# Second expert pass: half of the down projection as split float32r products, with new operand buffers and semaphore counts

A Trainium2 kernel in raw Bass, reviewed for correctness before it was run.

## The reference

~~~python
import numpy as np
import jax
import jax.numpy as jnp
def _softmax(x, axis=-1):
    return jax.nn.softmax(x, axis=axis)
def _gelu(x):
    return jax.nn.gelu(x, approximate=True)
def _silu(x):
    return jax.nn.silu(x)
def _sigmoid(x):
    return jax.nn.sigmoid(x)
def _layernorm(x, axis=-1, eps=1e-05):
    m = jnp.mean(x, axis=axis, keepdims=True)
    v = jnp.var(x, axis=axis, keepdims=True)
    return (x - m) / jnp.sqrt(v + eps)
def _scatter_add(tgt, idx, src, axis=0):
    return tgt.at[idx].add(src)
def _segment_sum(src, seg, n):
    return jax.ops.segment_sum(src, seg, n)
kernel_name = 'mk_macaron_d1_jaxref_r4_743593'
def setup_inputs(seed: int=0):
    np.random.seed(seed)
    _w = jnp.asarray
    def _L0_attn_setup():
        import jax, jax.numpy as jnp
        import numpy as np
        B, N, D, H = (4, 1024, 256, 16)
        HD = D // H
        MLP = 4 * D
        def _ln(x, w, b):
            m = x.mean(-1, keepdims=True)
            v = x.var(-1, keepdims=True)
            return (x - m) / jnp.sqrt(v + 1e-05) * w + b
        key = jax.random.key(seed)
        ks = jax.random.split(key, 12)
        s = 1.0 / np.sqrt(D)
        sm = 1.0 / np.sqrt(MLP)
        return {'q_x': jax.random.normal(ks[0], (B, N, D), jnp.float32), 'ln1_w': jnp.ones((D,), jnp.float32), 'ln1_b': jnp.zeros((D,), jnp.float32), 'wq': jax.random.normal(ks[1], (D, D), jnp.float32) * s, 'bq': jnp.zeros((D,), jnp.float32), 'wk': jax.random.normal(ks[2], (D, D), jnp.float32) * s, 'bk': jnp.zeros((D,), jnp.float32), 'wv': jax.random.normal(ks[3], (D, D), jnp.float32) * s, 'bv': jnp.zeros((D,), jnp.float32), 'wo': jax.random.normal(ks[4], (D, D), jnp.float32) * s, 'bo': jnp.zeros((D,), jnp.float32), 'ln2_w': jnp.ones((D,), jnp.float32), 'ln2_b': jnp.zeros((D,), jnp.float32), 'fc_w': jax.random.normal(ks[5], (D, MLP), jnp.float32) * s, 'fc_b': jnp.zeros((MLP,), jnp.float32), 'proj_w': jax.random.normal(ks[6], (MLP, D), jnp.float32) * sm, 'proj_b': jnp.zeros((D,), jnp.float32)}
    _L0_attn_in = _L0_attn_setup()
    def _L0_ffn_setup():
        import jax, jax.numpy as jnp
        import numpy as np
        D_MODEL = 256
        EXPERT_DIM = 1024
        N_EXPERTS = 8
        CAP_FACTOR = 0.5
        key = jax.random.key(seed)
        ks = jax.random.split(key, 7)
        inp = {'input': jax.random.normal(ks[0], (4, 1024, D_MODEL), dtype=jnp.float32), 'w_switch': jax.random.normal(ks[1], (D_MODEL, N_EXPERTS), dtype=jnp.float32) * 0.02, 'b_switch': jnp.zeros((N_EXPERTS,), jnp.float32), 'w1': jax.random.normal(ks[2], (N_EXPERTS, D_MODEL, EXPERT_DIM), dtype=jnp.float32) * 0.02, 'b1': jnp.zeros((N_EXPERTS, EXPERT_DIM), jnp.float32), 'w2': jax.random.normal(ks[3], (N_EXPERTS, EXPERT_DIM, D_MODEL), dtype=jnp.float32) * 0.02, 'b2': jnp.zeros((N_EXPERTS, D_MODEL), jnp.float32)}
        return inp
    _L0_ffn_in = _L0_ffn_setup()
    _d = {'L0_attn_q_x': _L0_attn_in['q_x'], 'L0_attn_ln1_w': _L0_attn_in['ln1_w'], 'L0_attn_ln1_b': _L0_attn_in['ln1_b'], 'L0_attn_wq': _L0_attn_in['wq'], 'L0_attn_bq': _L0_attn_in['bq'], 'L0_attn_wk': _L0_attn_in['wk'], 'L0_attn_bk': _L0_attn_in['bk'], 'L0_attn_wv': _L0_attn_in['wv'], 'L0_attn_bv': _L0_attn_in['bv'], 'L0_attn_wo': _L0_attn_in['wo'], 'L0_attn_bo': _L0_attn_in['bo'], 'L0_attn_ln2_w': _L0_attn_in['ln2_w'], 'L0_attn_ln2_b': _L0_attn_in['ln2_b'], 'L0_attn_fc_w': _L0_attn_in['fc_w'], 'L0_attn_fc_b': _L0_attn_in['fc_b'], 'L0_attn_proj_w': _L0_attn_in['proj_w'], 'L0_attn_proj_b': _L0_attn_in['proj_b'], 'L0_ffn_w_switch': _L0_ffn_in['w_switch'], 'L0_ffn_b_switch': _L0_ffn_in['b_switch'], 'L0_ffn_w1': _L0_ffn_in['w1'], 'L0_ffn_b1': _L0_ffn_in['b1'], 'L0_ffn_w2': _L0_ffn_in['w2'], 'L0_ffn_b2': _L0_ffn_in['b2']}
    _x0 = _d['L0_attn_q_x']
    _d['L0_attn_q_x'] = jax.random.normal(jax.random.fold_in(jax.random.key(seed), 1), (8, 512, 256), dtype=_x0.dtype)
    del _x0
    return _d
def reference(L0_attn_q_x, L0_attn_ln1_w, L0_attn_ln1_b, L0_attn_wq, L0_attn_bq, L0_attn_wk, L0_attn_bk, L0_attn_wv, L0_attn_bv, L0_attn_wo, L0_attn_bo, L0_attn_ln2_w, L0_attn_ln2_b, L0_attn_fc_w, L0_attn_fc_b, L0_attn_proj_w, L0_attn_proj_b, L0_ffn_w_switch, L0_ffn_b_switch, L0_ffn_w1, L0_ffn_b1, L0_ffn_w2, L0_ffn_b2):
    def _L0_attn_ref(q_x, ln1_w, ln1_b, wq, bq, wk, bk, wv, bv, wo, bo, ln2_w, ln2_b, fc_w, fc_b, proj_w, proj_b):
        import jax, jax.numpy as jnp
        import numpy as np
        B, N, D, H = (4, 1024, 256, 16)
        HD = D // H
        MLP = 4 * D
        def _ln(x, w, b):
            m = x.mean(-1, keepdims=True)
            v = x.var(-1, keepdims=True)
            return (x - m) / jnp.sqrt(v + 1e-05) * w + b
        b, n, c = q_x.shape
        xn = _ln(q_x, ln1_w, ln1_b)
        q = (xn @ wq + bq).reshape(b, n, H, HD).transpose(0, 2, 1, 3)
        k = (xn @ wk + bk).reshape(b, n, H, HD).transpose(0, 2, 1, 3)
        v = (xn @ wv + bv).reshape(b, n, H, HD).transpose(0, 2, 1, 3)
        fq = jax.nn.elu(q) + 1.0
        fk = jax.nn.elu(k) + 1.0
        kv = jnp.einsum('bhnd,bhne->bnde', fk, v)
        qkv = jnp.einsum('bhnd,bnde->bhne', fq, kv)
        k_sum = fk.sum(axis=1)
        qk = jnp.einsum('bhnd,bnd->bhn', fq, k_sum)
        attn = qkv / (qk[..., None] + 1e-06)
        attn = attn.transpose(0, 2, 1, 3).reshape(b, n, c)
        attn = attn @ wo + bo
        x = q_x + attn
        h = _ln(x, ln2_w, ln2_b)
        h = jax.nn.gelu(h @ fc_w + fc_b, approximate=False)
        return x + (h @ proj_w + proj_b)
    def _L0_ffn_ref(input, w_switch, b_switch, w1, b1, w2, b2):
        import jax, jax.numpy as jnp
        import numpy as np
        D_MODEL = 256
        EXPERT_DIM = 1024
        N_EXPERTS = 8
        CAP_FACTOR = 0.5
        B, S, D = input.shape
        T = B * S
        E = b_switch.shape[0]
        capacity = int(CAP_FACTOR * T / E)
        x = input.reshape(T, D)
        logits = x @ w_switch + b_switch
        probs = jax.nn.softmax(logits, axis=-1)
        pmax = probs.max(axis=-1)
        routes = probs.argmax(axis=-1)
        oh = (routes[:, None] == jnp.arange(E)[None, :]).astype(jnp.int32)
        pos = (jnp.cumsum(oh, axis=0) * oh).sum(-1) - 1
        keep = pos < capacity
        slot = jnp.where(keep, routes * capacity + pos, E * capacity)
        buf = jnp.zeros((E * capacity + 1, D), x.dtype).at[slot].set(x)
        buf_e = buf[:E * capacity].reshape(E, capacity, D)
        h = jax.nn.relu(jnp.einsum('ecd,edh->ech', buf_e, w1) + b1[:, None, :])
        y = jnp.einsum('ech,ehd->ecd', h, w2) + b2[:, None, :]
        y_flat = jnp.concatenate([y.reshape(E * capacity, D), jnp.zeros((1, D), x.dtype)], axis=0)
        out = jnp.where(keep[:, None], y_flat[slot], x)
        scale = pmax / jax.lax.stop_gradient(pmax)
        out = out * scale[:, None]
        return out.reshape(B, S, D)
    x = L0_attn_q_x
    x = x + 0.5 * _L0_ffn_ref(_layernorm(x, axis=-1), L0_ffn_w_switch, L0_ffn_b_switch, L0_ffn_w1, L0_ffn_b1, L0_ffn_w2, L0_ffn_b2)
    x = x + _L0_attn_ref(_layernorm(x, axis=-1), L0_attn_ln1_w, L0_attn_ln1_b, L0_attn_wq, L0_attn_bq, L0_attn_wk, L0_attn_bk, L0_attn_wv, L0_attn_bv, L0_attn_wo, L0_attn_bo, L0_attn_ln2_w, L0_attn_ln2_b, L0_attn_fc_w, L0_attn_fc_b, L0_attn_proj_w, L0_attn_proj_b)
    x = x + 0.5 * _L0_ffn_ref(_layernorm(x, axis=-1), L0_ffn_w_switch, L0_ffn_b_switch, L0_ffn_w1, L0_ffn_b1, L0_ffn_w2, L0_ffn_b2)
    return x
_drawn_inputs = setup_inputs
def setup_inputs(seed=0):
    import zlib
    import numpy as np
    out = dict(_drawn_inputs(seed))
    spreads = {'L0_attn_ln1_w': (1.0, 0.2),
     'L0_attn_ln1_b': (0.0, 0.391),
     'L0_attn_bq': (0.0, 0.8),
     'L0_attn_bk': (0.0, 0.8),
     'L0_attn_bv': (0.0, 0.384),
     'L0_attn_bo': (0.0, 0.1),
     'L0_attn_ln2_w': (1.0, 0.2),
     'L0_attn_ln2_b': (0.0, 0.1),
     'L0_attn_fc_b': (0.0, 0.1),
     'L0_attn_proj_b': (0.0, 0.1),
     'L0_ffn_b_switch': (0.0, 0.1),
     'L0_ffn_b1': (0.0, 0.304),
     'L0_ffn_b2': (0.0, 0.1)}
    factors = {'L0_attn_wq': 2.758}
    for name, (base, spread) in spreads.items():
        noise = np.random.default_rng([zlib.crc32(name.encode()), seed]).standard_normal(out[name].shape)
        drawn = base * np.exp(spread * noise) if base else spread * noise
        out[name] = jnp.asarray(drawn.astype(out[name].dtype))
    for name, factor in factors.items():
        out[name] = (out[name] * factor).astype(out[name].dtype)
    return out
~~~

## The kernel before

This version passed the check below.

Parts that the change does not touch are left out, as marked.

~~~python
from collections import namedtuple
from contextlib import ExitStack
import concourse.bass as bass
from concourse import mybir
F32 = mybir.dt.float32
F32R = mybir.dt.float32r
BF16 = mybir.dt.bfloat16
I32 = mybir.dt.int32
ALU = mybir.AluOpType
ACT = mybir.ActivationFunctionType
AX = mybir.AxisListType.X
P = 128
GROUP = 4
EPS = 1e-5
ATTN_EPS = 1e-6
CAP_FACTOR = 0.5
ExpertBufs = namedtuple("ExpertBufs", "table slot token scale rows unit stat mean_var rstd xts h fin")
ExpertSems = namedtuple("ExpertSems", "table token rows stat root unit turned xt xtl up relu down fin sent "
                                      "got1 got2 high1 low1")
Experts = namedtuple("Experts", "slots source target first end raw w1s w2s buf sem")
def build(nc, x_in, ln1_w, ln1_b, wq, bq, wk, bk, wv, bv, wo, bo, ln2_w, ln2_b,
          fc_w, fc_b, proj_w, proj_b, w_switch, b_switch, w1, b1, w2, b2, out):
    B, N, D = x_in.shape
    T = B * N
    NT = T // P
    NG = NT // GROUP
    KD = D // P
    HEADS = 16
    HD = D // HEADS
    HID = fc_w.shape[1]
    KM = HID // P
    E = b_switch.shape[0]
    CAP = int(CAP_FACTOR * T / E)
    SLOTS = E * CAP
    ST = CAP // P
    EH = w1.shape[2]
    KE = EH // P
    PAIRS = KE // 2
    GT = GROUP * P
    NOWHERE = 1 << 16
    SETS = P // 8
    BATCH = 4 * GROUP
    BATCHES = NT // BATCH
# ... lines 44 to 46 left out
    table = nc.dram_tensor("table", [SLOTS, 2], F32).ap()
    mid_rows = nc.dram_tensor("mid_rows", [T, D], F32).ap()
    late_rows = nc.dram_tensor("late_rows", [T, D], F32).ap()
    qkv_rows = nc.dram_tensor("qkv_rows", [3, T, D], F32).ap()
    with ExitStack() as ctx:
        def sem(name):
            return ctx.enter_context(nc.semaphore(name))
        def sems(name, n):
            return [sem(f"{name}{i}") for i in range(n)]
        def tile(stack, name, shape, dt=F32):
            return stack.enter_context(nc.sbuf_tensor(name, shape, dt))
        def tiles(stack, name, n, shape, dt=F32):
            return [tile(stack, f"{name}{i}", shape, dt) for i in range(n)]
        def f32(ap):
            return ap.bitcast(F32)
        bank = [ctx.enter_context(nc.psum_tensor(f"bank{i}", [P, 512], F32)) for i in range(8)]
# ... lines 63 to 68 left out
        LATE_FROM = NT - 2 * GROUP
# ... lines 70 to 77 left out
        C_FCB = E * KE
        C_LN = C_FCB + KM
        BO, PB = 0, D
        PROJ, BIASES = 3, 5 + E
# ... lines 82 to 112 left out
        s_aslot = sem("a_slotted")
        s_atab, s_apass, s_amade, s_astored = (
            sem("a_slots_made"), sem("a_pass_factors"), sem("a_passed"), sem("a_stored"))
        s_piece = sems("piece_loaded", 4)
        s_shift, s_shifted = sem("last_row_spread"), sem("qkv_rows_shifted")
        s_whigh = sem("middle_high_made")
        s_wlow = sem("middle_low_made")
        s_bstat, s_broot, s_bturn, s_bfeat = sem("b_stats"), sem("b_roots"), sem("b_turned"), sem("b_features")
        s_blog, s_blge, s_blt = sem("b_logits"), sem("b_logits_out"), sem("b_logits_turned")
        s_bpick, s_bexp, s_bseen, s_bcount = sem("b_picked"), sem("b_exped"), sem("b_seen"), sem("b_counted")
        s_bdisp, s_bident, s_bfac, s_bmade = sem("b_dispatched"), sem("b_numbered"), sem("b_factors"), sem("b_passed")
        s_bsent, s_bstored = sems("b_sent", 2), sems("b_stored", 2)
        s_bplace = sem("b_passed_in_place")
        s_bpos, s_bmark, s_blate, s_bslot = sem("b_places_and_slots"), sem("b_marked"), sem("b_late_factors"), sem("b_slotted")
        one = {f: sem(f"experts_{f}") for f in ("table", "token", "stat", "root", "unit", "turned", "xt", "xtl",
                                                "up", "relu", "down", "fin", "high1", "low1")}
        expert_sems = ExpertSems(
            rows=[sems(f"experts_rows{b}", ST) for b in range(3)], sent=sems("experts_sent", 4),
            got1=sems("experts_got1", PAIRS), got2=sems("experts_got2", PAIRS), **one)
        def weight_buffers(stack, name):
            raw = tile(stack, f"{name}_raw", [P, KD, EH])
            w2s = tiles(stack, f"{name}_w2", 2, [P, KE, D])
            w1s = [tiles(stack, f"{name}_w1{b}", 2, [P, KD, EH], F32R) for b in range(2)]
            return raw, w1s, w2s
        def experts(stack, name, second, slots, source, target):
            raw, w1s, w2s = weight_buffers(stack, name)
            n = f"x{name}"
            table = tile(stack, f"{n}_table", [P, E * ST, 2]) if second else None
            slot = tile(stack, f"{n}_slot", [P, E * ST, 1], I32)[:]
            scale = tile(stack, f"{n}_scale", [P, E * ST, 1])[:]
            buf = ExpertBufs(
                table=table, slot=slot, scale=scale,
                token=tile(stack, f"{n}_token", [P, E * ST], I32),
                rows=tiles(stack, f"{n}_rows", 3, [P, ST, D]),
                unit=tiles(stack, f"{n}_unit", 2, [P, ST, D]),
                stat=tiles(stack, f"{n}_stat", 2, [P, ST, 6]),
                mean_var=tiles(stack, f"{n}_mv", 2, [P, ST, 2]),
                rstd=tiles(stack, f"{n}_rstd", 2, [P, ST]),
                xts=[tiles(stack, f"{n}_xt{b}", 2, [P, KD, CAP], F32R) for b in range(2)],
                h=tiles(stack, f"{n}_h", 4, [P, 2, CAP]),
                fin=tiles(stack, f"{n}_fin", 4, [P, D]))
            return Experts(slots, source, target, second * E, (second + 1) * E, raw, w1s, w2s, buf, expert_sems)
        with ExitStack() as phase:
            x_all = tile(phase, "x_all", [P, NT, D])
            tile(phase, "below_values", [P, 2, SETS, 32])
            xa = experts(phase, "a", 0, None, x_rows, mid_rows)
            small_a = tile(phase, "ra_small", [P, 9, NT])
            mv_a = tile(phase, "ra_mv", [P, NT, 2])
            fold_q = tile(phase, "fold_q", [P, 3, KD, 3])
            bias_q = tile(phase, "bias_q", [3, D])
            bias_q_parts = tiles(phase, "bias_q_part", 2, [3, D], F32R)
            rstd_a = tile(phase, "ra_rstd", [P, NT])
            with ExitStack() as inner:
                piece_raw = tiles(inner, "piece_raw", 2, [P, KM * D])
            xt_a = [rows[:, s].rearrange("p (k t) -> p k t", k=KD) for rows in xa.buf.rows + xa.buf.unit[0:1]
                    for s in range(ST)]
            lgt_a = tiles(phase, "ra_lgt", 2, [P, P])
# ... lines 170 to 178 left out
            PARTS, MARKS = 5, 6
# ... lines 180 to 242 left out
        B_TURN, B_QK, B_V, B_ATT, B_KV, B_UP, B_DOWN = 0, 1, 2, 3, 4, 5, 6
# ... lines 244 to 259 left out
        MID_STEPS = NT + 11
        ATTENTION_OVER = NT + 4
        UP_FROM = 10
        STAGED = NG - 1
# ... lines 264 to 285 left out
        PASSED_IN_STEPS = (NG - 2) * GROUP
        LAST_SENT = PASSED_IN_STEPS - GROUP
        HELPED = 7
# ... lines 289 to 308 left out
        LATE = 6
        LN_OF = {2: 2}
        def ln_column(i, k):
            return cols[:, C_LN + i * KD + k:C_LN + i * KD + k + 1]
        FOLD = 4
        SHIFTED = 3 * KD
# ... lines 315 to 317 left out
            return sum(c[0] <= i for c in chunks)
        def piece_view(i):
            _, n, parts = pieces[i]
            return piece_raw[i % 2][:, 0:n * (parts[-1][1] + parts[-1][2])].rearrange("p (k n) -> p k n", k=n)
        def piece_cut(i, w, k, c, given):
            cut = w[:, k, c:c + D]
            if i == 0 and c == 0:
                return cut.rearrange("p (h d) -> p d h", h=HEADS) if given else cut.rearrange("p (d h) -> p d h", d=HD)
            return cut
        block = ctx.enter_context(nc.Block())
        @block.sync
        def _(sp):
            def load_weights(x, ex, c):
                a, b = c * 2 * P, (c + 1) * 2 * P
                if x > ex.first:
                    sp.wait_ge(ex.sem.low1, (x - 1) * PAIRS + c + 1)
                sp.dma_start(ex.raw[:, :, a:b],
                             w1[x - ex.first, :, a:b].rearrange("(k p) n -> p k n", p=P)).then_inc(ex.sem.got1[c], 16)
                if x >= ex.first + 2:
                    sp.wait_ge(ex.sem.down, (x - 2) * PAIRS + c + 1)
                sp.dma_start(ex.w2s[x % 2][:, 2 * c:2 * c + 2],
                             w2[x - ex.first, a:b].rearrange("(k p) n -> p k n", p=P)).then_inc(ex.sem.got2[c], 16)
            def store_passed(n):
                sp.wait_ge(s_bmade, n + 2)
                sp.dma_start(out_rows[n * P:(n + 2) * P, :].rearrange("(t p) d -> p t d", p=P),
                             pass_b[:, n % GROUP:n % GROUP + 2]).then_inc(s_bstored[n // 2 % 2], 16)
            def store_in_place(n):
                g, first = n // GROUP, n % (2 * GROUP)
                sp.wait_ge(s_bplace, n - PASSED_IN_STEPS + 2)
                sp.dma_start(out_rows[n * P:(n + 2) * P, :].rearrange("(t p) d -> p t d", p=P),
                             x2[:, first:first + 2]).then_inc(s_bstored[n // 2 % 2], 16)
# ... lines 349 to 363 left out
            sp.wait_ge(s_pool_const, 4)
            sp.dma_start(table.rearrange("(p c) r -> p c r", p=P), blank[:]).then_inc(s_blank, 16)
            col_parts = [(b1.rearrange("e (m p) -> (e m) p", p=P), E * KE),
                         (fc_b.rearrange("(m p) -> m p", p=P), KM)]
# ... lines 368 to 387 left out
            def read_table(ex):
                sp.dma_start(ex.buf.table[:], ex.slots.rearrange("(c p) r -> p c r", p=P)).then_inc(ex.sem.table, 16)
            def load_piece(i):
                view = piece_view(i)
# ... lines 392 to 446 left out
            for i in range(4):
                sp.wait_ge(xa.sem.sent[i], 16 * (E * ST // 4))
            sp.wait_ge(xa.sem.down, E * PAIRS)
            sp.wait_ge(s_wlow, len(chunks))
            sp.wait_ge(s_folded, 2)
# ... lines 452 to 485 left out
        def _(pool):
# ... lines 487 to 605 left out
            def roots_z(st, n):
# ... lines 607 to 610 left out
                pool.tensor_tensor(st[:, 8:10], st[:, 8:10], minus_half[:, 0:2], ALU.pow).then_inc(s_rsz, 1)
            def root(st, stat, rs, n):
                pool.wait_ge(stat, 2 * (n + 1))
                pool.tensor_scalar(st[:, 7:8], st[:, 7:8], EPS, None, ALU.add).then_inc(rs, 1)
                pool.wait_ge(rs, 2 * n + 1)
                pool.tensor_tensor(st[:, 8:9], st[:, 7:8], minus_half[:, 0:1], ALU.pow).then_inc(rs, 1)
            def low_hidden(g, m):
                u = g * KM + m
                pool.wait_ge(s_hid, 2 * (u + 1))
                if u >= 3:
                    pool.wait_ge(s_down, u - 2)
                pool.tensor_tensor(hids[1][u % 3][:], hid[u % 2][:], f32(hids[0][u % 3][:]),
                                   ALU.subtract).then_inc(s_hidl, 1)
            for i in range(4):
                pool.wait_ge(xa.sem.sent[i], 16 * (E * ST // 4))
            pool.wait_ge(xa.sem.down, E * PAIRS)
            pool.wait_ge(s_wlow, len(chunks))
            pool.wait_ge(s_folded, 2)
# ... lines 629 to 665 left out
        def _(act):
            def features(n, src):
                act.wait_ge(s_bturn, n + 1)
                if n >= GROUP:
                    act.wait_ge(s_blog, n // GROUP)
                act.copy(feat[n % GROUP][:], src[:, 0:D].rearrange("p (k t) -> p k t", k=KD)).then_inc(s_bfeat, 1)
            def logits_out_b(g, src):
                act.wait_ge(s_blog, g + 1)
                if g >= 1:
                    act.wait_ge(s_blt, g)
                act.copy(lgt_b[:], src[:, 0:P]).then_inc(s_blge, 1)
            def soften(g):
                act.wait_ge(s_bpick, 7 * g + 4)
                if g >= 2:
                    act.wait_ge(s_bdisp, 9 * (g - 2) + 2)
                act.activation(ex_b[g % 2][:], sub_b[g % 2][:], ACT.Exp).then_inc(s_bexp, 1)
            def identify(g):
                if g >= 2:
                    act.wait_ge(s_bsent[g % 2], 64 * (g // 2))
                act.copy(entry_b[g % 2][:, :, 0], row_number[:, g * GROUP:(g + 1) * GROUP]).then_inc(s_bident, 1)
            def high_weights(x, ex, c):
                cut = (slice(None), slice(None), slice(c * 2 * P, (c + 1) * 2 * P))
                act.wait_ge(ex.sem.got1[c], 16 * (x + 1))
                if x >= ex.first + 2:
                    act.wait_ge(ex.sem.up, (x - 2) * PAIRS + c + 1)
                act.copy(ex.w1s[x % 2][0][cut], ex.raw[cut]).then_inc(ex.sem.high1, 1)
            def turn_rows(x, ex):
                src = bank[4][:].rearrange("p (k c) -> p k c", k=KD)
                act.wait_ge(ex.sem.turned, x + 1)
                if x >= ex.first + 2:
                    act.wait_ge(ex.sem.up, (x - 1) * PAIRS)
                act.copy(ex.buf.xts[x % 2][0][:], src).then_inc(ex.sem.xt, 1)
            def relus(x, j, ex):
                u = x * PAIRS + j
                dst = bank[u % 2]
                for i in range(2):
                    m = (x - ex.first) * KE + 2 * j + i
                    bias = cols[:, m:m + 1]
                    if i == 0:
                        act.wait_ge(ex.sem.up, u + 1)
                    if i == 0 and u >= ex.first * PAIRS + 4:
                        act.wait_ge(ex.sem.down, u - 3)
                    act.activation(ex.buf.h[u % 4][:, i], dst[:, i * CAP:(i + 1) * CAP], ACT.Relu,
                                   bias=bias).then_inc(ex.sem.relu, 1)
            def run_experts(ex, between=None):
                turn_rows(ex.first, ex)
                for u in range(ex.first * PAIRS, ex.end * PAIRS + 2):
                    x, j = divmod(u, PAIRS)
                    if x < ex.end:
                        relus(x, j, ex)
                        if j == 2 and x + 1 < ex.end:
                            turn_rows(x + 1, ex)
                    if x + 1 < ex.end:
                        high_weights(x + 1, ex, j)
                    if x < ex.end and between:
                        between(u)
            def turned_rows(n):
                act.wait_ge(s_aturn, n + 1)
                if n >= 8:
                    act.wait_ge(s_alog, n // GROUP - 1)
                act.copy(xt_a[n % 8], bank[n % 3][:, 0:D].rearrange("p (k t) -> p k t", k=KD)).then_inc(s_axt, 1)
            def logits_out(g):
                act.wait_ge(s_alog, g + 1)
                if g >= 2:
                    act.wait_ge(s_alt, g - 1)
                act.copy(lgt_a[g % 2][:], bank[4][:, 0:P]).then_inc(s_alge, 1)
            def soften_a(b):
                these = slice(b * BATCH, (b + 1) * BATCH)
                act.wait_ge(s_apick, 7 * b + 4)
                act.activation(ex_a[:, these], sub_a[:, these], ACT.Exp).then_inc(s_aexp, 1)
            def pass_rows(g):
                for n in range(g * GROUP, (g + 1) * GROUP):
                    if n % BATCH == 0:
                        act.wait_ge(s_apass, 4 * (n // BATCH + 1))
                    act.activation(x_all[:, n], x_all[:, n], ACT.Identity, bias=small_a[:, 7, n:n + 1],
                                   scale=small_a[:, 8, n:n + 1]).then_inc(s_amade, 1)
            act.wait_ge(s_pool_const, 1)
            act.activation(empty_a[:, 0:1], minus_half[:, 0:1], ACT.Exp).then_inc(s_aexp, 1)
# ... lines 744 to 753 left out
            act.wait_ge(s_cols_t, 1)
            act.copy(cols[:], bank[2][:, 0:col_rows]).then_inc(s_cols, 1)
            pass_rows(0)
            soften_a(1)
            for g in range(1, NG):
                pass_rows(g)
            def middle_weights(u):
                if LATE <= u < LATE + len(chunks):
# ... lines 762 to 767 left out
                    if i in LN_OF:
                        act.activation(high, given, ACT.Identity, scale=ln_column(LN_OF[i], k)).then_inc(s_whigh, 1)
                    else:
                        act.copy(high, given).then_inc(s_whigh, 1)
            run_experts(xa, middle_weights)
            def turn_zn(n):
                act.wait_ge(s_znt, n + 1)
                if n >= 2:
                    act.wait_ge(s_vv, n - 1)
                act.copy(xnts[0][n % 2][:], bank[B_TURN][:, 0:D].rearrange("p (k t) -> p k t", k=KD)).then_inc(s_xnh, 1)
            def turn_h(n):
                g, t = divmod(n, GROUP)
# ... lines 780 to 784 left out
            def qkv(n):
                soft = feats[n % 2][:, 0:2 * D]
                act.wait_ge(s_qk, n + 1)
                if n >= 2:
                    act.wait_ge(s_grid[n % 2], 16 * (n // 2))
                act.activation(soft, bank[B_QK][:], ACT.Relu, scale=-1.0).then_inc(s_soft, 1)
                act.wait_ge(s_soft, 2 * n + 1)
                act.activation(soft, soft, ACT.Exp, scale=-1.0).then_inc(s_soft, 1)
                act.wait_ge(s_vv, n + 1)
                act.copy(feats[n % 2][:, 2 * D:3 * D], bank[B_V][:, 0:D]).then_inc(s_val, 1)
            def help_queries(n):
                act.wait_ge(s_grid[n % 2], 16 * (n // 2 + 1))
# ... lines 797 to 800 left out
            def copy_kvt(n):
                act.wait_ge(s_st1, n + 1)
                if n >= 1:
                    act.wait_ge(s_kvturn, n)
                act.copy(kvt[:], bank[B_ATT][:].rearrange("p (i c) -> p i c", i=4)).then_inc(s_kvt, 1)
            def gelus(g, m):
                b, u = B_QK if g == STAGED and m % 2 else B_UP, g * KM + m
# ... lines 808 to 884 left out
        def _(dve):
# ... lines 886 to 932 left out
            def dispatch(g):
# ... lines 934 to 940 left out
                dve.wait_ge(s_bdisp, step + 3)
                dve.tensor_scalar(sm[:, 1], sm[:, 0], float(CAP), float(NOWHERE), ALU.is_gt, ALU.mult).then_inc(s_bdisp, 1)
                dve.scalar_tensor_tensor(out=sm[:, 2], in0=best[:, 1], scalar=float(-CAP), in1=sm[:, 0],
                                         op0=ALU.mult, op1=ALU.add).then_inc(s_bdisp, 1)
# ... lines 945 to 975 left out
            def factors_late(g):
# ... lines 977 to 989 left out
                dve.wait_ge(s_blate, step + 5)
                dve.tensor_tensor(total, factor, parts_b[:, these, 0], ALU.subtract).then_inc(s_blate, 1)
                dve.wait_ge(s_blate, step + 6)
                dve.tensor_copy(parts_b[:, these, 1], total).then_inc(s_blate, 1)
                dve.wait_ge(s_blate, step + 7)
                dve.tensor_tensor(parts_b[:, these, 2], total, parts_b[:, these, 1], ALU.subtract).then_inc(s_blate, 1)
                dve.wait_ge(s_blate, step + 8)
                parts = [P, GROUP, E, 3]
# ... lines 998 to 1009 left out
            def tokens_b():
# ... lines 1011 to 1013 left out
                dve.wait_ge(s_bpos, 5)
                dve.wait_ge(xb.sem.table, 16)
                dve.tensor_tensor(found_b[:, 0], found_b[:, 0], xb.buf.table[:, :, 0], ALU.add).then_inc(s_bpos, 1)
                dve.wait_ge(s_bpos, 6)
                dve.tensor_scalar(xb.buf.token[:], found_b[:, 0], 1.0, 0.0, ALU.subtract, ALU.max).then_inc(xb.sem.token, 1)
            def slots_b():
                factor = bank[B_DOWN + 1][:, 0:E * ST * 3].rearrange("p (c f) -> p c f", f=3)
# ... lines 1021 to 1024 left out
                dve.scalar_tensor_tensor(out=xb.buf.slot[:, :, 0], in0=found_b[:, 0], scalar=-1.0, in1=found_b[:, 1],
                                         op0=ALU.add, op1=ALU.add).then_inc(s_bpos, 1)
                dve.tensor_tensor(xb.buf.scale[:, :, 0], found_b[:, 2], xb.buf.table[:, :, 1], ALU.add).then_inc(s_bpos, 1)
                dve.wait_ge(s_bpos, 10)
            def passed(n):
                g, i = divmod(n, GROUP)
                if i == 0:
                    dve.wait_ge(s_bfac, 4 * (g + 1))
                if n >= GROUP:
                    dve.wait_ge(s_bstored[n // 2 % 2], 16 * (n // GROUP))
                dve.tensor_scalar(pass_b[:, n % GROUP], x2[:, n % (2 * GROUP)], fac_b[g % 2][:, 3, i:i + 1],
                                  fac_b[g % 2][:, 2, i:i + 1], ALU.mult, ALU.add).then_inc(s_bmade, 1)
            def low_weights(x, ex, c):
                high, low = ex.w1s[x % 2]
                cut = (slice(None), slice(None), slice(c * 2 * P, (c + 1) * 2 * P))
                dve.wait_ge(ex.sem.high1, x * PAIRS + c + 1)
                dve.tensor_tensor(low[cut], ex.raw[cut], f32(high[cut]), ALU.subtract).then_inc(ex.sem.low1, 1)
            def norm_rows(x, ex, meanwhile=None):
                buf, unit = ex.buf.rows[x % 3], ex.buf.unit[x % 2]
                st, mv, rs = ex.buf.stat[x % 2], ex.buf.mean_var[x % 2], ex.buf.rstd[x % 2]
                for s in range(ST):
                    dve.wait_ge(ex.sem.rows[x % 3][s], 16 * (x // 3 + 1))
                    dve.bn_stats(st[:, s], buf[:, s]).then_inc(ex.sem.stat, 1)
                    if s == 0 and meanwhile:
                        meanwhile(0, PAIRS // 2)
                for s in range(ST):
                    dve.wait_ge(ex.sem.stat, 2 * ST * x + s + 1)
                    dve.bn_aggr(mv[:, s], st[:, s]).then_inc(ex.sem.stat, 1)
                for s in range(ST):
                    if s == 0:
                        dve.wait_ge(ex.sem.root, 2 * (x + 1))
                    if s == 0 and x >= ex.first + 2:
                        dve.wait_ge(ex.sem.turned, x - 1)
                    dve.tensor_scalar(unit[:, s], buf[:, s], mv[:, s, 0:1], rs[:, s:s + 1], ALU.subtract,
                                      ALU.mult).then_inc(ex.sem.unit, 1)
                if meanwhile:
                    meanwhile(PAIRS // 2, PAIRS)
            def low_rows(x, ex):
                hi, lo = ex.buf.xts[x % 2]
                dve.wait_ge(ex.sem.xt, x + 1)
                dve.tensor_tensor(lo[:], bank[4][:].rearrange("p (k c) -> p k c", k=KD), f32(hi[:]),
                                  ALU.subtract).then_inc(ex.sem.xtl, 1)
            def finish(x, ex):
                dst, buf = bank[2 + x % 2], ex.buf.rows[x % 3]
                for s in range(ST):
                    c = x * ST + s
                    if s == 0:
                        dve.wait_ge(ex.sem.down, (x + 1) * PAIRS)
                    if c >= ex.first * ST + 4:
                        dve.wait_ge(ex.sem.sent[c % 4], 16 * (c // 4))
                    dve.scalar_tensor_tensor(out=ex.buf.fin[c % 4][:], in0=dst[:, s * D:(s + 1) * D],
                                             scalar=ex.buf.scale[:, c - ex.first * ST], in1=buf[:, s], op0=ALU.mult,
                                             op1=ALU.add).then_inc(ex.sem.fin, 1)
            def run_experts(ex, between=None, meanwhile=None):
                if ex.slots is None:
                    dve.wait_ge(s_atab, 3)
                    dve.tensor_scalar(ex.buf.token[:], ex.buf.slot[:, :, 0], T - 1, None, ALU.min).then_inc(ex.sem.token, 1)
                    dve.tensor_reduce(scale_a, found[:, :, 2:PARTS], AX, ALU.add).then_inc(s_atab, 1)
                    middle_biases()
                    dve.wait_ge(s_atab, 4)
                norm_rows(ex.first, ex, meanwhile)
                low_rows(ex.first, ex)
                for u in range(ex.first * PAIRS, ex.end * PAIRS + 2):
                    x, j = divmod(u, PAIRS)
                    if x < ex.end:
                        if j == 0 and x + 1 < ex.end:
                            norm_rows(x + 1, ex)
                        if j == 2 and x + 1 < ex.end:
                            low_rows(x + 1, ex)
                    if u >= ex.first * PAIRS + 2:
                        px, pj = divmod(u - 2, PAIRS)
                        if pj == PAIRS - 1:
                            finish(px, ex)
                    if x + 1 < ex.end:
                        low_weights(x + 1, ex, j)
                    if x < ex.end and between:
                        between(u)
            dve.memset(ones_bf[:], 1.0).then_inc(s_dve_const, 1)
            dve.memset(f32(ones_two[:]), 0.0).then_inc(s_dve_const, 1)
            dve.memset(centred[:], 0.0).then_inc(s_centred, 1)
# ... lines 1105 to 1117 left out
            def choose_a(b):
# ... lines 1119 to 1129 left out
                dve.wait_ge(s_apick, step + 2)
                dve.tensor_reduce(best, lgb_a[:, these], AX, ALU.max).then_inc(s_apick, 1)
                dve.wait_ge(s_apick, step + 3)
                dve.tensor_tensor(sub_a[:, these], lgb_a[:, these], best.unsqueeze(2).broadcast_to(wide),
                                  ALU.subtract).then_inc(s_apick, 1)
                dve.wait_ge(s_apick, step + 4)
                dve.scalar_tensor_tensor(out=mask_a[:, these], in0=sub_a[:, these], scalar=0.0, in1=wins, op0=ALU.is_ge,
                                         op1=ALU.mult).then_inc(s_apick, 1)
                dve.wait_ge(s_apick, step + 5)
                dve.tensor_reduce(first, mask_a[:, these], AX, ALU.max).then_inc(s_apick, 1)
                dve.wait_ge(s_apick, step + 6)
                dve.tensor_tensor(hot_a[:, these], wins, first.unsqueeze(2).broadcast_to(wide),
# ... lines 1142 to 1148 left out
            def factors_a(b):
# ... lines 1150 to 1163 left out
                dve.tensor_tensor(rest_a[:, these], factor_a[:, these], parts_a[:, these, 2],
                                  ALU.subtract).then_inc(s_adisp, 1)
                dve.wait_ge(s_adisp, step + 6)
                dve.tensor_copy(parts_a[:, these, 3], rest_a[:, these]).then_inc(s_adisp, 1)
                dve.wait_ge(s_adisp, step + 7)
                dve.tensor_tensor(parts_a[:, these, 4], rest_a[:, these], parts_a[:, these, 3],
                                  ALU.subtract).then_inc(s_adisp, 1)
                dve.wait_ge(s_adisp, step + 8)
                if b == 0:
# ... lines 1173 to 1190 left out
            def middle_biases():
# ... lines 1192 to 1196 left out
                dve.wait_ge(s_bias_split, 1)
                dve.tensor_tensor(low[:], bias_raw[:], f32(high[:]), ALU.subtract).then_inc(s_bias_split, 1)
                dve.wait_ge(s_bias_split, 2)
                dve.tensor_copy(high_q, by_dim).then_inc(s_bias_split, 1)
                dve.wait_ge(s_bias_split, 3)
                dve.tensor_tensor(low_q, by_dim, f32(high_q), ALU.subtract).then_inc(s_bias_split, 1)
                dve.tensor_copy(bias_q[:], bias_raw[0:3, :]).then_inc(s_bias_split, 1)
            for g in range(NG):
                stats_a(g)
                if g == 0:
                    dve.wait_ge(s_mean, 1)
                    dve.tensor_tensor(centred[:, :, 0:E], switch_w[:], bank[7][:, 0:E].unsqueeze(1).broadcast_to([P, KD, E]),
                                      ALU.subtract).then_inc(s_centred, 1)
                    dve.wait_ge(s_pool_const, 9)
                    dve.tensor_copy(first_wins[:], expert_i[:]).then_inc(s_dve_const, 1)
# ... lines 1212 to 1418 left out
        def _(pe):
            def mm(dst, left, right, start=False, stop=False):
                return pe.matmul(dst, left, right, start=start, stop=stop, skip_group_check=True)
            def product(dst, left, right, first, last):
                (lh, ll), (rh, rl) = left, right
                mm(dst, lh, rh, start=first)
                mm(dst, lh, rl)
                return mm(dst, ll, rh, stop=last)
            def add_bias(dst, rows, first):
                mm(dst, ones_two[:, 0:P], rows, start=first)
            def turn(dst, src, start=True, stop=True):
                return pe.matmul(dst, src, ident[:], is_transpose=True, start=start, stop=stop, skip_group_check=True)
            def turned(n, dst):
# ... lines 1432 to 1444 left out
            def count(g, dst):
# ... lines 1446 to 1451 left out
                pe.wait_ge(s_bseen, 2 * g + 1)
                mm(dst, ones_bf[:], seen_sum[:, g % 2:g % 2 + 1].broadcast_to([P, GROUP, E]), stop=True).then_inc(s_bcount, 1)
            def slot_numbers(g):
                sums = bank[B_DOWN][:, 0:E * ST * 2].rearrange("p (e s f) -> p s e f", s=ST, f=2)
# ... lines 1456 to 1471 left out
            def turn_rows(x, ex):
                dst, unit = bank[4], ex.buf.unit[x % 2]
                pe.wait_ge(ex.sem.unit, ST * (x + 1))
                if x > ex.first:
                    pe.wait_ge(ex.sem.xtl, x)
                for k in range(KD):
                    for s in range(ST):
                        last = turn(dst[:, k * CAP + s * P:k * CAP + (s + 1) * P], unit[:, s, k * P:(k + 1) * P])
                last.then_inc(ex.sem.turned, 1)
            def up(x, j, ex):
                u = x * PAIRS + j
                dst = bank[u % 2]
                hi, lo = ex.w1s[x % 2]
                xh, xl = ex.buf.xts[x % 2]
                if j == 0:
                    pe.wait_ge(ex.sem.xtl, x + 1)
                pe.wait_ge(ex.sem.low1, u + 1)
                if u >= ex.first * PAIRS + 2:
                    pe.wait_ge(ex.sem.relu, 2 * (u - 1))
                for i in range(2):
                    m = 2 * j + i
                    for k in range(KD):
                        last = product(dst[:, i * CAP:(i + 1) * CAP],
                                       (hi[:, k, m * P:(m + 1) * P], lo[:, k, m * P:(m + 1) * P]),
                                       (xh[:, k], xl[:, k]), k == 0, k == KD - 1)
                last.then_inc(ex.sem.up, 1)
            def down(x, j, ex):
                u = x * PAIRS + j
                dst = bank[2 + x % 2]
                h, w = ex.buf.h[u % 4], ex.w2s[x % 2]
                if j == 0:
                    if x >= ex.first + 2:
                        pe.wait_ge(ex.sem.fin, ST * (x - 1))
                    if x == 0:
                        pe.wait_ge(s_bias_rows, 32)
                        pe.wait_ge(s_pool_const, 10)
                        pe.wait_ge(s_dve_const, 6)
                    for s in range(ST):
                        add_bias(dst[:, s * D:(s + 1) * D], bias_rows[:, (2 + x - ex.first) * D:(3 + x - ex.first) * D], s == 0)
                pe.wait_ge(ex.sem.relu, 2 * (u + 1))
                pe.wait_ge(ex.sem.got2[j], 16 * (x + 1))
                for i in range(2):
                    m = 2 * j + i
                    for s in range(ST):
                        last = mm(dst[:, s * D:(s + 1) * D], h[:, i, s * P:(s + 1) * P], w[:, m], stop=m == KE - 1)
                last.then_inc(ex.sem.down, 1)
            def run_experts(ex, between=None):
                turn_rows(ex.first, ex)
                for u in range(ex.first * PAIRS, ex.end * PAIRS + 2):
                    x, j = divmod(u, PAIRS)
                    if x < ex.end:
                        up(x, j, ex)
                        if j == 2 and x + 1 < ex.end:
                            turn_rows(x + 1, ex)
                    if u >= ex.first * PAIRS + 2:
                        px, pj = divmod(u - 2, PAIRS)
                        down(px, pj, ex)
                    if between:
                        between(u)
            def turn_x(n):
                g = n // GROUP
                pe.wait_ge(*((s_x[n], 16) if g == 0 else (s_x[GROUP + g - 1], 16)))
                if n >= 3:
                    pe.wait_ge(s_axt, n - 2)
# ... lines 1536 to 1552 left out
            def count_a(b):
# ... lines 1554 to 1559 left out
                for j in range(BATCH - 1):
                    mm(dst[:, j + 1:], ones_bf[:], hot_a[:, b0 + j:b0 + j + 1].broadcast_to([P, BATCH - 1 - j, E]))
                mm(dst, ones_bf[:], seen_a[:, b:b + 1].broadcast_to([P, BATCH, E]), stop=True).then_inc(s_acount, 1)
            def slot_tokens(b):
                sums = bank[7][:, 0:E * ST * PARTS].rearrange("p (e s f) -> p s e f", s=ST, f=PARTS)
# ... lines 1565 to 1590 left out
            pe.matmul(bank[2][:, 0:col_rows], col_src[:], ident[0:col_rows, 0:col_rows], is_transpose=True,
                      start=True, stop=True).then_inc(s_cols_t, 1)
            slot_tokens(0)
            count_a(1)
# ... lines 1595 to 1797 left out
_INS = ["L0_attn_q_x", "L0_attn_ln1_w", "L0_attn_ln1_b", "L0_attn_wq", "L0_attn_bq", "L0_attn_wk", "L0_attn_bk",
# ... lines 1799 to 1801 left out
_OUTS = [((8, 512, 256), "float32")]
def kernel(**inputs):
# ... lines 1804 to 1809 left out
    for name in _INS:
        a = _np.ascontiguousarray(inputs[name])
        arrays[f"in_{name}_dram"] = a
        args.append(nc.dram_tensor(f"in_{name}_dram", a.shape, _mybir.dt.from_np(a.dtype), kind="ExternalInput").ap())
    for i, (shape, dtype) in enumerate(_OUTS):
        dt = _mybir.dt.from_np(_np.dtype(dtype))
        args.append(nc.dram_tensor(f"out_{i}_dram", shape, dt, kind="ExternalOutput").ap())
# ... lines 1817 to 1820 left out
~~~

## The change

In the second expert pass, the first two of each expert's four hidden pairs now go through the down projection as three float32r matmuls on high and low parts, instead of float32 matmuls. The scalar engine rounds `w2` and the relu output into high parts, and the vector engine subtracts to get the low parts. `parts_made` and `relus_made` give the new running totals of `high1`, `low1` and `relu`, and `hlow` reports each finished low hidden part. The first pass has `split` 0 and keeps its old path.

~~~diff
--- before.py
+++ after.py
@@ -13,12 +13,12 @@
 GROUP = 4
 EPS = 1e-5
 ATTN_EPS = 1e-6
 CAP_FACTOR = 0.5
-ExpertBufs = namedtuple("ExpertBufs", "table slot token scale rows unit stat mean_var rstd xts h fin")
+ExpertBufs = namedtuple("ExpertBufs", "table slot token scale rows unit stat mean_var rstd xts h fin hs")
 ExpertSems = namedtuple("ExpertSems", "table token rows stat root unit turned xt xtl up relu down fin sent "
-                                      "got1 got2 high1 low1")
-Experts = namedtuple("Experts", "slots source target first end raw w1s w2s buf sem")
+                                      "got1 got2 high1 low1 hlow")
+Experts = namedtuple("Experts", "slots source target first end raw w1s w2s buf sem split w2p")
 def build(nc, x_in, ln1_w, ln1_b, wq, bq, wk, bk, wv, bv, wo, bo, ln2_w, ln2_b,
           fc_w, fc_b, proj_w, proj_b, w_switch, b_switch, w1, b1, w2, b2, out):
     B, N, D = x_in.shape
     T = B * N
@@ -124,9 +124,9 @@
         s_bsent, s_bstored = sems("b_sent", 2), sems("b_stored", 2)
         s_bplace = sem("b_passed_in_place")
         s_bpos, s_bmark, s_blate, s_bslot = sem("b_places_and_slots"), sem("b_marked"), sem("b_late_factors"), sem("b_slotted")
         one = {f: sem(f"experts_{f}") for f in ("table", "token", "stat", "root", "unit", "turned", "xt", "xtl",
-                                                "up", "relu", "down", "fin", "high1", "low1")}
+                                                "up", "relu", "down", "fin", "high1", "low1", "hlow")}
         expert_sems = ExpertSems(
             rows=[sems(f"experts_rows{b}", ST) for b in range(3)], sent=sems("experts_sent", 4),
             got1=sems("experts_got1", PAIRS), got2=sems("experts_got2", PAIRS), **one)
         def weight_buffers(stack, name):
@@ -136,8 +136,11 @@
             return raw, w1s, w2s
         def experts(stack, name, second, slots, source, target):
             raw, w1s, w2s = weight_buffers(stack, name)
             n = f"x{name}"
+            split = SPLIT if second else 0
+            w2p = [tiles(stack, f"{name}_w2p{b}", 2, [P, 2 * SPLIT, D], F32R) for b in range(2)] if second else None
+            hs = [tiles(stack, f"{n}_hs{b}", SPLIT, [P, 2, CAP], F32R) for b in range(2)] if second else None
             table = tile(stack, f"{n}_table", [P, E * ST, 2]) if second else None
             slot = tile(stack, f"{n}_slot", [P, E * ST, 1], I32)[:]
             scale = tile(stack, f"{n}_scale", [P, E * ST, 1])[:]
             buf = ExpertBufs(
@@ -149,10 +152,17 @@
                 mean_var=tiles(stack, f"{n}_mv", 2, [P, ST, 2]),
                 rstd=tiles(stack, f"{n}_rstd", 2, [P, ST]),
                 xts=[tiles(stack, f"{n}_xt{b}", 2, [P, KD, CAP], F32R) for b in range(2)],
                 h=tiles(stack, f"{n}_h", 4, [P, 2, CAP]),
-                fin=tiles(stack, f"{n}_fin", 4, [P, D]))
-            return Experts(slots, source, target, second * E, (second + 1) * E, raw, w1s, w2s, buf, expert_sems)
+                fin=tiles(stack, f"{n}_fin", 4, [P, D]), hs=hs)
+            return Experts(slots, source, target, second * E, (second + 1) * E, raw, w1s, w2s, buf, expert_sems, split, w2p)
+        SPLIT = 2
+        def parts_made(x, c, second):
+            return x * PAIRS + max(x - E, 0) * SPLIT + c + (min(c, SPLIT) if x >= E else 0) + 1 + second
+        def relus_made(u, whole):
+            x, j = divmod(u, PAIRS)
+            split = max(x - E, 0) * SPLIT + (min(j + whole, SPLIT) if x >= E else 0)
+            return 2 * (u + 1) + split
         with ExitStack() as phase:
             x_all = tile(phase, "x_all", [P, NT, D])
             tile(phase, "below_values", [P, 2, SETS, 32])
             xa = experts(phase, "a", 0, None, x_rows, mid_rows)
@@ -329,9 +339,9 @@
         def _(sp):
             def load_weights(x, ex, c):
                 a, b = c * 2 * P, (c + 1) * 2 * P
                 if x > ex.first:
-                    sp.wait_ge(ex.sem.low1, (x - 1) * PAIRS + c + 1)
+                    sp.wait_ge(ex.sem.low1, parts_made(x - 1, c, False))
                 sp.dma_start(ex.raw[:, :, a:b],
                              w1[x - ex.first, :, a:b].rearrange("(k p) n -> p k n", p=P)).then_inc(ex.sem.got1[c], 16)
                 if x >= ex.first + 2:
                     sp.wait_ge(ex.sem.down, (x - 2) * PAIRS + c + 1)
@@ -688,8 +698,13 @@
                 act.wait_ge(ex.sem.got1[c], 16 * (x + 1))
                 if x >= ex.first + 2:
                     act.wait_ge(ex.sem.up, (x - 2) * PAIRS + c + 1)
                 act.copy(ex.w1s[x % 2][0][cut], ex.raw[cut]).then_inc(ex.sem.high1, 1)
+                if c < ex.split:
+                    act.wait_ge(ex.sem.got2[c], 16 * (x + 1))
+                    if x >= ex.first + 2:
+                        act.wait_ge(ex.sem.down, (x - 2) * PAIRS + c + 1)
+                    act.copy(ex.w2p[0][x % 2][:, 2 * c:2 * c + 2], ex.w2s[x % 2][:, 2 * c:2 * c + 2]).then_inc(ex.sem.high1, 1)
             def turn_rows(x, ex):
                 src = bank[4][:].rearrange("p (k c) -> p k c", k=KD)
                 act.wait_ge(ex.sem.turned, x + 1)
                 if x >= ex.first + 2:
@@ -706,8 +721,11 @@
                     if i == 0 and u >= ex.first * PAIRS + 4:
                         act.wait_ge(ex.sem.down, u - 3)
                     act.activation(ex.buf.h[u % 4][:, i], dst[:, i * CAP:(i + 1) * CAP], ACT.Relu,
                                    bias=bias).then_inc(ex.sem.relu, 1)
+                if j < ex.split:
+                    act.wait_ge(ex.sem.relu, relus_made(u, False))
+                    act.copy(ex.buf.hs[0][j][:], ex.buf.h[u % 4][:]).then_inc(ex.sem.relu, 1)
             def run_experts(ex, between=None):
                 turn_rows(ex.first, ex)
                 for u in range(ex.first * PAIRS, ex.end * PAIRS + 2):
                     x, j = divmod(u, PAIRS)
@@ -1036,10 +1054,20 @@
                                   fac_b[g % 2][:, 2, i:i + 1], ALU.mult, ALU.add).then_inc(s_bmade, 1)
             def low_weights(x, ex, c):
                 high, low = ex.w1s[x % 2]
                 cut = (slice(None), slice(None), slice(c * 2 * P, (c + 1) * 2 * P))
-                dve.wait_ge(ex.sem.high1, x * PAIRS + c + 1)
+                dve.wait_ge(ex.sem.high1, parts_made(x, c, False))
                 dve.tensor_tensor(low[cut], ex.raw[cut], f32(high[cut]), ALU.subtract).then_inc(ex.sem.low1, 1)
+                if c < ex.split:
+                    pair = slice(2 * c, 2 * c + 2)
+                    dve.wait_ge(ex.sem.high1, parts_made(x, c, True))
+                    dve.tensor_tensor(ex.w2p[1][x % 2][:, pair], ex.w2s[x % 2][:, pair], f32(ex.w2p[0][x % 2][:, pair]),
+                                      ALU.subtract).then_inc(ex.sem.low1, 1)
+            def low_hidden(u, ex):
+                j = u % PAIRS
+                dve.wait_ge(ex.sem.relu, relus_made(u, True))
+                dve.tensor_tensor(ex.buf.hs[1][j][:], ex.buf.h[u % 4][:], f32(ex.buf.hs[0][j][:]),
+                                  ALU.subtract).then_inc(ex.sem.hlow, 1)
             def norm_rows(x, ex, meanwhile=None):
                 buf, unit = ex.buf.rows[x % 3], ex.buf.unit[x % 2]
                 st, mv, rs = ex.buf.stat[x % 2], ex.buf.mean_var[x % 2], ex.buf.rstd[x % 2]
                 for s in range(ST):
@@ -1085,8 +1113,10 @@
                 norm_rows(ex.first, ex, meanwhile)
                 low_rows(ex.first, ex)
                 for u in range(ex.first * PAIRS, ex.end * PAIRS + 2):
                     x, j = divmod(u, PAIRS)
+                    if u > ex.first * PAIRS and (u - 1) // PAIRS < ex.end and (u - 1) % PAIRS < ex.split:
+                        low_hidden(u - 1, ex)
                     if x < ex.end:
                         if j == 0 and x + 1 < ex.end:
                             norm_rows(x + 1, ex)
                         if j == 2 and x + 1 < ex.end:
@@ -1484,11 +1514,11 @@
                 hi, lo = ex.w1s[x % 2]
                 xh, xl = ex.buf.xts[x % 2]
                 if j == 0:
                     pe.wait_ge(ex.sem.xtl, x + 1)
-                pe.wait_ge(ex.sem.low1, u + 1)
+                pe.wait_ge(ex.sem.low1, parts_made(x, j, False))
                 if u >= ex.first * PAIRS + 2:
-                    pe.wait_ge(ex.sem.relu, 2 * (u - 1))
+                    pe.wait_ge(ex.sem.relu, relus_made(u - 2, False))
                 for i in range(2):
                     m = 2 * j + i
                     for k in range(KD):
                         last = product(dst[:, i * CAP:(i + 1) * CAP],
@@ -1507,14 +1537,23 @@
                         pe.wait_ge(s_pool_const, 10)
                         pe.wait_ge(s_dve_const, 6)
                     for s in range(ST):
                         add_bias(dst[:, s * D:(s + 1) * D], bias_rows[:, (2 + x - ex.first) * D:(3 + x - ex.first) * D], s == 0)
-                pe.wait_ge(ex.sem.relu, 2 * (u + 1))
-                pe.wait_ge(ex.sem.got2[j], 16 * (x + 1))
+                if j < ex.split:
+                    pe.wait_ge(ex.sem.low1, parts_made(x, j, True))
+                    pe.wait_ge(ex.sem.hlow, (x - ex.first) * ex.split + j + 1)
+                else:
+                    pe.wait_ge(ex.sem.relu, relus_made(u, True))
+                    pe.wait_ge(ex.sem.got2[j], 16 * (x + 1))
                 for i in range(2):
                     m = 2 * j + i
                     for s in range(ST):
-                        last = mm(dst[:, s * D:(s + 1) * D], h[:, i, s * P:(s + 1) * P], w[:, m], stop=m == KE - 1)
+                        out, rows = dst[:, s * D:(s + 1) * D], slice(s * P, (s + 1) * P)
+                        if j < ex.split:
+                            last = product(out, (ex.buf.hs[0][j][:, i, rows], ex.buf.hs[1][j][:, i, rows]),
+                                           (ex.w2p[0][x % 2][:, m], ex.w2p[1][x % 2][:, m]), False, m == KE - 1)
+                        else:
+                            last = mm(out, h[:, i, rows], w[:, m], stop=m == KE - 1)
                 last.then_inc(ex.sem.down, 1)
             def run_experts(ex, between=None):
                 turn_rows(ex.first, ex)
                 for u in range(ex.first * PAIRS, ex.end * PAIRS + 2):
~~~

## The check

The check is the build for the chip, then a run in the instruction-level simulator with its race detector on. The run must end, and the outputs must be finite and agree with the reference within bounds. The ways it can end:

A. it passes
B. a data race: two accesses to the same memory (SBUF, PSUM or DRAM) that nothing orders, a PSUM bank conflict among them
C. a semaphore race: a wait that different increments can meet, or an increment or clear that is not ordered with a wait and can change what the wait sees
D. deadlock or hang: instructions wait on each other for ever, whether the build finds the cycle, the simulator stops, or the run times out
E. NaN or inf turns up in an output or on the way
F. wrong values: finite, but they differ from the reference by more than the check allows
G. a read of memory that was never written or still holds another tile's data, or an access out of bounds
H. the build refuses the kernel: no space, an operand or instruction that the hardware rules do not allow, or a check of the builder such as low-precision accumulation
I. the chip stops the program with an error

## The review, before the run

Sizes: E=8, PAIRS=4, ST=2, CAP=256, SPLIT=2. The second pass runs x=8..15, u=32..63, on semaphores shared with the first pass.

**Counts on `high1` and `low1`.** After the first pass each stands at 32. Expert 8 makes 33 (w1, c=0), 34 (w2, c=0), 35, 36, 37, 38. `parts_made(8,0,False)` is 33, `(8,0,True)` 34, `(8,1,True)` 36, `(8,2,False)` 37, and `(9,0,False)` 36+2+0+1=39. All match. For x<8 the formula reduces to `x*PAIRS+c+1`. The loader, `low_weights`, `up` and `down` all use it.

**Counts on `relu`.** The base is 64. u=32 makes 66, and its copy 67. u=33 makes 69 and 70, u=34 makes 72, u=35 makes 74, and u=36 makes 76. `relus_made` gives the same values; for u=36 it is 74+2+0. The ACT copy waits for its own two relus with `relus_made(u, False)`, so the same-engine read after write is closed.

**`hlow`.** The vector engine raises it once per (x, j<2), in order. `down` waits for `(x - ex.first) * ex.split + j + 1`. The first pass never raises it.

**Reuse of `hs` and `h`.** Both return at u+4. ACT waits `down, u-3`, so `down(u-4)` is finished. That step waited on `hlow`, hence on DVE's read and ACT's copy. `hs[1]` is written only after `relus_made(u, True)`, which follows that same ACT wait.

**Reuse of `w2p` and `w2s`.** ACT waits `down, (x-2)*PAIRS+c+1` before refilling `w2p[0][x%2]`; DVE follows through `high1`. The DMA into `w2s` waits on the same `down`. `down` waits on `low1` at `parts_made(x, j, True)`, so ACT's and DVE's new reads of `w2s` are covered.

**Cycles.** `down(x,j)` sits in PE slot (x,j+2) and needs DVE's `low_hidden` from slot (x,j+1). That needs ACT's relus in slot (x,j). ACT's `high_weights(x+1,j)` in slot (x,j) needs `got2` for x+1, hence `down(x-1,j)`, an earlier PE slot. DVE's `low_weights(x+1,j)` needs that same ACT slot. No edge points forward. The last `low_hidden` runs at u=62, inside the loop.

**`got2`.** The cumulative 16*(x+1) is right. The overlap of successive loads on one counter already existed for the PE wait.

**PSUM.** `add_bias` still opens the bank; `product` gets `first=False`, and `last` carries the increment. The PSUM page of the Trainium skill says a matmul without the first flag adds where bits are set, and the bias has set them.

**Operands and numerics.** The high parts come from an ACT copy into F32R and the low parts from a DVE subtract into F32R, as w1 already does. Shapes agree: [P,2,D] and [P,2,CAP]. m reaches only 3 in `[P, 2*SPLIT, D]`. The dropped low-by-low term is tiny, and no routing follows this pass.

**Names.** `SPLIT` is bound before `experts` is called. The tuple fields match the constructor order. `out` is local to `down`.

**Least trust: allocation in the second pass.** `w2p` adds 4×4 KiB and `hs` 4×2 KiB, so 24 KiB per partition, on an expert set of about 86 KiB. The SBUF page of the Trainium skill leaves about 208 KiB usable. The middle phase's tiles are not shown, so the fit cannot be proved. The new tiles also precede `table`, `rows` and the rest, moving those up. `w2p` is written when the first expert's weights are prepared, earlier than the `rows` data would be. If that address still held a live middle tile, it would race. ACT's write follows the `got2` load and the loader's own waits, which makes this less likely. First-pass addresses are unchanged, since `second` is 0 there.

Chances: A 71%, B 10%, C 2%, D 4%, E 1%, F 2%, G 2%, H 7%, I 1%.

Forecast: A

## The result

The version failed with a semaphore race.

~~~text
SemaphoreRace: SP (I-1024) increments semaphore 206:experts_got20 from 144 to 160 and is not ordered after Activation (I-3823)'s wait for it >= 144, which can be met by SP (I-1011) (incremented it to 144) and also by this update: on hardware the wait may pass after either.
~~~

## The repair

A later version passed the same check. Against the failing version:

~~~diff
--- before.py
+++ after.py
@@ -339,18 +339,20 @@
         def _(sp):
             def load_weights(x, ex, c):
                 a, b = c * 2 * P, (c + 1) * 2 * P
                 if x > ex.first:
                     sp.wait_ge(ex.sem.low1, parts_made(x - 1, c, False))
                 sp.dma_start(ex.raw[:, :, a:b],
                              w1[x - ex.first, :, a:b].rearrange("(k p) n -> p k n", p=P)).then_inc(ex.sem.got1[c], 16)
                 if x >= ex.first + 2:
                     sp.wait_ge(ex.sem.down, (x - 2) * PAIRS + c + 1)
+                if x > ex.first and c < ex.split:
+                    sp.wait_ge(ex.sem.high1, parts_made(x - 1, c, True))
                 sp.dma_start(ex.w2s[x % 2][:, 2 * c:2 * c + 2],
                              w2[x - ex.first, a:b].rearrange("(k p) n -> p k n", p=P)).then_inc(ex.sem.got2[c], 16)
             def store_passed(n):
                 sp.wait_ge(s_bmade, n + 2)
                 sp.dma_start(out_rows[n * P:(n + 2) * P, :].rearrange("(t p) d -> p t d", p=P),
                              pass_b[:, n % GROUP:n % GROUP + 2]).then_inc(s_bstored[n // 2 % 2], 16)
             def store_in_place(n):
                 g, first = n // GROUP, n % (2 * GROUP)
                 sp.wait_ge(s_bplace, n - PASSED_IN_STEPS + 2)
~~~

## Why

The fault lies in who waits on `got2` and when, against what releases the next load that raises it.

The semaphore in the message, `experts_got20`, is `got2[0]`, the counter of the `w2` loads with c=0. Each load adds 16. The eight experts of the first pass bring it to 128, so x=8 brings it to 144 and x=9 to 160. SP (I-1011) is therefore the load for x=8 and SP (I-1024) the load for x=9. The Activation wait for 144 is the new line in `high_weights`, at x=8, c=0:

`act.wait_ge(ex.sem.got2[c], 16 * (x + 1))`

In ACT's order this wait comes after the copy of `w1` into `ex.w1s`. That copy raises `high1` to 33, and DVE's subtract then raises `low1` to 33. In `load_weights`, the one wait that applies to x=9, c=0 is for that:

`sp.wait_ge(ex.sem.low1, parts_made(x - 1, c, False))`

`parts_made(8, 0, False)` is 33. The other wait in the loader, `if x >= ex.first + 2:`, does not apply, because x=9 and `ex.first` is 8. So SP can issue the `w2` load for x=9 while ACT still stands at its wait for 144. Nothing says that the x=8 load has landed by then. Both loads raise the same counter, and the wait can be met by either, which is what the message says.

The gap is not limited to the first pair: at x=9 the same holds for c=1. For x from 10 to 15 the loader also waits for `down` of x-2. For c of 0 and 1 that step waits on `hlow` of (x-2, c), which DVE raises after `low_weights` of (x-1, c) in its own order, and that call waits for ACT's `w2` copy of x-1. Those loads are therefore already ordered after ACT's wait. The tool names only one case.

The repair adds two lines, in front of the `w2` load:

`if x > ex.first and c < ex.split:`
`sp.wait_ge(ex.sem.high1, parts_made(x - 1, c, True))`

For x=9, c=0 the value is 34, which is reached when ACT has finished the copy of the x=8 `w2` pair. ACT passes its `got2` wait before that copy, so the next increment is ordered after the wait. Within the second pass, the load of x on `got2[0]` or `got2[1]` then starts only after that of x-1 has landed and been copied by ACT. This is a cure and not a way around the check: two such loads in the second pass can no longer be in flight on one counter. Both added lines belong to it. The wait stands after the `raw` load, so that load is not held back, and with `split` 0 the first pass is untouched.

One point stays open. PE's own wait, `pe.wait_ge(ex.sem.got2[j], 16 * (x + 1))`, was accepted in the earlier version, and for j of 2 and 3 it is still accepted in the repaired one. In the lines shown, the load of x+1 is not ordered after that wait either. The order may lie in sync-engine lines that are left out. It may also be that the checker objects only when the increment comes after a wait that has already passed. The runs do not decide between these. Where the x=8 load stands against the printed `sp.wait_ge(xa.sem.down, E * PAIRS)` at the end of the first pass also lies in lines left out.

## On a chip

It could do harm on a chip: the DMA page of the Trainium skill says that each DMA engine posts its own share of the 16, so two loads in flight on one semaphore can fill the count before the earlier one has fully landed. ACT would then round `w2s` bytes that had not all arrived, which can give wrong weights without an error. This rests on that page and on the code; no chip run is shown.

## The review in hindsight

The review reached the right counter and then dropped it: "The cumulative 16*(x+1) is right. The overlap of successive loads on one counter already existed for the PE wait." The overlap is real, but it was assumed that what passed for PE's wait would pass for a new wait. ACT's wait is on another engine and at an earlier point. It was never placed against the lines that release the next load.

Two printed lines show the gap. In `high_weights` the `got2` wait follows the `w1` copy. In `load_weights` the load for x=9 needs only `parts_made(x - 1, c, False)`, which that earlier copy leads to through DVE, and `x >= ex.first + 2` is false. Asking what orders the increment to 160 after the wait for 144 would have found nothing in the printed lines.

The review later argued that "ACT's write follows the `got2` load", taking the wait as proof that the load had landed. Its counts for `high1`, `low1` and `relu` agree with the code. Its largest doubt was allocation, and C got 2%.

## What to carry to other kernels

When a new engine waits on a DMA's running count and nothing else shows it that the DMA has landed, find the line, or the chain of waits across engines, that holds back the next DMA on the same semaphore until that wait has passed or the counted DMA has landed. A correct threshold is not enough, since two loads in flight can fill the count together. An older wait on the same counter that passed the check proves nothing for a new wait at an earlier point. If the release of the next load depends only on a step before the wait, one repair is to make the loader also wait for the step that follows it, after checking that this closes no cycle.
